# A change to a kernel

A Trainium2 kernel in raw Bass. Each change is traced through the code before it is run; then its result is given, and at the end why.

## The inputs

The reference program's inputs, by name, type and shape:

~~~text
L0_attn_x: float32 [4, 1024, 128]
L0_attn_Wqkv: float32 [128, 384]
L0_attn_Wproj: float32 [128, 128]
L0_ffn_Wg: float32 [128, 512]
L0_ffn_bg: float32 [512]
L0_ffn_Wu: float32 [128, 512]
L0_ffn_bu: float32 [512]
L0_ffn_Wd: float32 [512, 128]
L0_ffn_bd: float32 [128]
L0_ffn_Wq: float32 [128, 512]
L0_ffn_keys: float32 [4, 64, 2, 64]
L0_ffn_down_embed: float32 [512, 128]
L0_ffn_up_embed: float32 [512, 128]
~~~

## The kernel

This version passes the check below. Parts that the changes do not touch are left out, as marked.

~~~python
import numpy as np
import concourse.bass as bass
from concourse import mybir
from contextlib import ExitStack
F32 = mybir.dt.float32
BF16 = mybir.dt.bfloat16
ALU = mybir.AluOpType
ACT = mybir.ActivationFunctionType
AX = mybir.AxisListType
START = 1
B, T, D = 4, 1024, 128
H, DH = 16, 8
F = 512
NEXP, NKEYS, RH, KPH = 512, 64, 4, 8
HALF = D // 2
P = 128
NT = T // P
CHUNK = 512
NC = T // CHUNK
TPC = CHUNK // P
NF = F // P
PAIRS = H // 2
GROUPS = H // 4
XI = NEXP // NKEYS
TERMS = [(0, 0), (0, 1), (1, 0), (0, 2), (1, 1), (2, 0)]
KQ = len(TERMS) * DH
ROWS = P // 2
SCALE = float(DH) ** -0.5
MASKED = -1.0e30
EPS = 1e-5
NCAND = 20
def max_units(st):
    c, half = st // 2, st % 2
    units = []
    for i in range(c * TPC, (c + 1) * TPC):
        for k0 in range(0, P * (i + 1), CHUNK):
            w = min(CHUNK, P * (i + 1) - k0)
            n = max(1, CHUNK // w)
            units += [(i, k0, w, list(range(h + e, h + 2 * n, 2)))
                      for h in range(half * H // 2, (half + 1) * H // 2, 2 * n) for e in range(2)]
    return units
STAGES_A = 2 * NC
EXP_UNITS = []
# ... lines 44 to 47 left out
UNITS = len(EXP_UNITS)
PRODS = UNITS // 4
CHUNK1 = GROUPS * TPC * 4
STAGE_STARTS = [0, CHUNK1 // 2, CHUNK1, (CHUNK1 + UNITS) // 2]
NRING = 4
NSB = 2
def chunk_of(n):
    return int(n >= CHUNK1)
def last_product(c, g):
    return (0, CHUNK1)[c] // 4 + (g + 1) * (c + 1) * TPC - 1
COPIERS = ("scalar", "vector")
COPIED_BY = {k: "scalar" for k in ("negmaxT", "sim", "down", "gate", "yT")}
COPIED_BY.update({k: "vector" for k in ("max", "xT", "qkv", "parts", "up", "experts", "y", "outT")})
SUMS = [("hidden", c, NF - 1) for c in range(NC)] + [("out", c, NF) for c in range(NC)]
NSUM = len(SUMS)
RETRIEVAL = [("sim", 0), ("top", 1.5), ("cand", 2.5), ("best", 3.5), ("dif", 4.3), ("weights", 5),
             ("zsum", 6.2), ("zinv", 7), ("keep", 9), ("inside", 14), ("clip", 15)]
STAGES = [kind for kind, _ in RETRIEVAL]
PREPARE = ("ln", "xn", "xT", "qkv", "split", "parts", "gate", "up")
EARLY = 14
PHASES = [("A", len(max_units(0)) + EARLY, 0.75), ("P", UNITS, 0.85), ("M", 2 * NC * NF, 1.35)]
MAX_BY = [0, 6, 46, 108]
RETRIEVE_AT = [("M", 9.5, 0), ("A", 5, 0), ("P", 4, 0), ("P", 24, 0), ("P", 46, 0), ("P", 68, 2), ("P", 90, 2),
               ("P", 112, 2)]
EXPERTS_AT = (43, 136)
PREP_AT, PREP_STEP = 92, 10
def build_slots():
    slots = {}
    line, now, begin = [], 0.0, {}
    for phase, steps, length in PHASES:
# ... lines 78 to 81 left out
    total = now
    def put(phase, step, *tasks):
        slots.setdefault((phase, step), []).extend(tasks)
    def put_at(time, *tasks):
        time %= total
        _, phase, k = next((e for e in line if e[0] >= time), line[0])
        put(phase, k, *tasks)
# ... lines 89 to 102 left out
    for n, (phase, start, slack) in enumerate(RETRIEVE_AT):
        for kind, after in RETRIEVAL:
# ... lines 105 to 116 left out
    for c in range(NC):
        for g in range(GROUPS):
            at = 4 * (last_product(c, g) + 1) + 2
            put(*(("P", at) if at < UNITS else ("M", 0)), ("ycopy", c, g))
            put(*(("P", at + 3) if at < UNITS else ("M", 1)), ("y", c, g))
    put("P", CHUNK1 + 10, ("yT", 0))
    for e in range(NF + 1):
        put("P", CHUNK1 + 13 + 2 * e, ("out", 0, e))
        put("M", 4 + e // 3, ("out", 1, e))
    put("P", CHUNK1 + 26, ("outT", 0))
    put("M", 3, ("yT", 1))
    put("M", 8, ("outT", 1))
    put("P", PREP_AT - 20, ("ln",))
    for c in range(NC):
        put("P", PREP_AT - 12 + 4 * c, ("xn", c))
        put("P", PREP_AT - 8 + 4 * c, ("xT", c))
    for n in range(NT + 1):
        at = PREP_AT + PREP_STEP * n
        if n >= 1:
            put("P", at - 2, ("split", n - 1))
        if n < NT:
            put("P", at, ("qkv", n))
        if n >= 1:
            put("P", at + 2, ("parts", n - 1))
    for k in range(NC * NF):
        slots.setdefault(("M", k), []).insert(0, ("gate", k // NF, k % NF))
        slots.setdefault(("M", NC * NF + k), []).insert(0, ("up", k // NF, k % NF))
    return slots
SLOTS = build_slots()
ALONE = [("ln",), ("xn", 0), ("xT", 0), ("xn", 1), ("xT", 1)]
for _n in range(NT + 1):
    if _n < NT:
        ALONE.append(("qkv", _n))
    if _n >= 1:
        ALONE += [("split", _n - 1), ("parts", _n - 1)]
def is_next(phase, t):
    return t[0] in PREPARE or phase == "M" and t[0] in STAGES
class Pass:
    def __init__(self, i, j, base=0, copy_base=None):
        self.i, self.j = i, j
        self.base = base
        self.copy_base = copy_base or {r: 0 for r in COPIERS}
        self.steps = [("P", 0, ALONE)] if i is None else []
        for phase, count, _ in PHASES:
            if i is not None or phase == "M":
                self.steps += [(phase, k, [t for t in SLOTS.get((phase, k), [])
                                           if (j if is_next(phase, t) else i) is not None]) for k in range(count)]
        self.order = [t for _, _, tasks in self.steps for t in tasks if t[0] in COPIED_BY]
        self.ring = {t: k for k, t in enumerate(self.order)}
# ... lines 166 to 168 left out
    def batch(self, phase, t):
        return self.j if is_next(phase, t) else self.i
FIRST = Pass(None, 0)
FULL = Pass(0, 1)
def bases(i):
    return len(FIRST.order) + i * len(FULL.order), {r: FIRST.count[r] + i * FULL.count[r] for r in COPIERS}
def loop_pass(i):
    return Pass(i, i + 1, *bases(i))
LAST = Pass(B - 1, None, *bases(B - 1))
class Steps:
    def __init__(self, engine, sem, per_pass):
        self.engine, self.sem, self.per, self.base, self.n, self.first = engine, sem, per_pass, 0, 0, 0
    def begin(self, p):
        if p.i is not None:
            self.first = self.first or self.n
            self.base = self.first + p.i * self.per
        self.n = 0
    def mark(self, ins):
        ins.then_inc(self.sem, 1)
        self.n += 1
        return self.n
    def need(self, n):
        self.engine.wait_ge(self.sem, START + self.base + n)
    def end(self, p):
        if p.i is not None:
            assert self.n == (self.per if p.j is not None else self.per - self.first), (self.n, self.per, self.first)
def build(nc, x, wqkv, wproj, wg, bg, wu, bu, wd, bd, wq, keys, down, up, rope, out):
    ctx = ExitStack()
    with ctx:
        def sb(name, shape, dt=F32):
            return ctx.enter_context(nc.sbuf_tensor(name, shape, dt))
        def sem(name):
            return ctx.enter_context(nc.semaphore(name))
        parts_dram = nc.dram_tensor("parts_scratch", (2, 3, P, T), BF16, kind="Internal").ap()
        negmax_dram = nc.dram_tensor("negmax_scratch", (2, 2, 3, PAIRS // 2, T), BF16, kind="Internal").ap()
        ident = sb("ident", [P, P])
        identb = sb("identb", [P, P], BF16)
        mask_qk = sb("mask_qk", [P, P], BF16)
        mask_kq = sb("mask_kq", [P, P], BF16)
        rope_sb = sb("rope_sb", [P, 2, NT, DH])
        wqkv_sb = sb("wqkv_sb", [P, 3 * D])
        wproj_sb = sb("wproj_sb", [P, D])
        wg_sb = sb("wg_sb", [P, F])
        wu_sb = sb("wu_sb", [P, F])
        wd_sb = sb("wd_sb", [P, NF, D])
        up_sb = sb("up_sb", [P, NF, D])
        downT = sb("downT", [P, NEXP])
        wsim = sb("wsim", [P, 2, RH, NKEYS])
        bg_sb = sb("bg_sb", [P, NF])
        bu_sb = sb("bu_sb", [P, NF])
        bd_sb = sb("bd_sb", [P, 1])
        half_neg = sb("half_neg", [P, NT])
        eps = sb("eps", [P, NT])
        zero_rows = sb("zero_rows", [3, 1, T], BF16)
        carrier = sb("carrier", [P, 1])
        NPT = 3
        pT = sb("pT", [P, NPT, 4, CHUNK])
        wq_sb = pT[:, 0, 0, :].rearrange("p (h a n) -> p h a n", h=RH, a=2)
        keys_sb = pT[0:NKEYS, 0, 1, :].rearrange("p (h a n) -> p h a n", h=RH, a=2)
        down_sb = pT[:, 0, 2, :].rearrange("p (t d) -> p t d", t=NF)
        wqT = sb("wqT", [P, P])
        keysT = sb("keysT", [P, NKEYS])
        xin = sb("xin", [P, NT, D])
        stats = sb("stats", [P, NT, 6])
        meanvar = sb("meanvar", [P, NT, 2])
        vareps = sb("vareps", [P, NT])
        rstd = sb("rstd", [P, NT])
        xn = sb("xn", [P, NT, D])
        xnT_next = sb("xnT_next", [P, T])
        xnT = sb("xnT", [P, T])
        qk = sb("qk", [P, 2, 2 * H, DH])
        rot_a = sb("rot_a", [P, 2, 2 * H, DH])
        rot_b = sb("rot_b", [P, 2, 2 * H, DH])
        rot = sb("rot", [P, 2 * H, DH])
        rest = sb("rest", [P, 2 * D])
        parts = sb("parts", [P, 2, 3, 2 * D], BF16)
        partsT = sb("partsT", [P, 2, 3, T], BF16)
        qs = sb("qs", [P, PAIRS, T], BF16)
        ks = sb("ks", [P, PAIRS, T], BF16)
        VW = (H - 1) * (DH + 1) + 32
        vaug = sb("vaug", [P, NT, VW])
        vaug_next = sb("vaug_next", [P, NT, VW])
# ... lines 251 to 270 left out
        ND = RH * (KPH + XI + NKEYS)
# ... lines 272 to 275 left out
        exz = sb("exz", [P, RH, XI])
        ssum = sb("ssum", [P, RH, XI, NKEYS])
        wsum = sb("wsum", [P, RH, XI * NKEYS])
        coef4 = wsum
        inside = sb("inside", [P, RH])
        inside1 = sb("inside1", [P, 1])
        clipped = sb("clipped", [P, 1])
        coef = sb("coef", [P, TPC, NEXP])
        hidden_sum = sb("hidden_sum", [P, NC, CHUNK])
        oT = sb("oT", [P, CHUNK])
        xres = sb("xres", [P, TPC, D])
        osb = sb("osb", [P, TPC, D])
        sum_bank = ctx.enter_context(nc.psum_tensor("sum_bank", [P, CHUNK], F32))
        ring = ctx.enter_context(nc.psum_tensor("ring", [P, NRING, CHUNK], F32))
        sbank = ctx.enter_context(nc.psum_tensor("sbank", [P, NSB, CHUNK], F32))
        ybank = ctx.enter_context(nc.psum_tensor("ybank", [P, CHUNK], F32))
        ringb = [ring[:, k, :].bitcast(BF16) for k in range(NRING)]
        weights_loaded = sem("weights_loaded")
        consts_made = sem("consts_made")
        pool_setup = sem("pool_setup")
        setup_filled = sem("setup_filled")
        setup_copied = sem("setup_copied")
        x_loaded = sem("x_loaded")
        res_loaded = sem("res_loaded")
        stats_done = sem("stats_done")
        var_ready = sem("var_ready")
        rstd_ready = sem("rstd_ready")
        xn_ready = sem("xn_ready")
        ring_filled = sem("ring_filled")
        ring_copied_scalar = sem("ring_copied_scalar")
        ring_copied_vector = sem("ring_copied_vector")
        ring_copied = {"scalar": ring_copied_scalar, "vector": ring_copied_vector}
        sum_filled = sem("sum_filled")
        sum_read = sem("sum_read")
        qk_copied = sem("qk_copied")
        rot_ready = sem("rot_ready")
        parts_ready = sem("parts_ready")
        parts_stored = sem("parts_stored")
        parts_loaded = sem("parts_loaded")
        xnT_moved = sem("xnT_moved")
        v_moved = sem("v_moved")
        negmax_ready = sem("negmax_ready")
        negmax_stored = sem("negmax_stored")
        negmax_loaded = sem("negmax_loaded")
        scores_filled = sem("scores_filled")
        probs_ready = sem("probs_ready")
        probs_used = sem("probs_used")
        yT4_ready = sem("yT4_ready")
        dif_ready = sem("dif_ready")
        edif_ready = sem("edif_ready")
# ... lines 326 to 331 left out
        out_stored = sem("out_stored")
        pool_steps = sem("pool_steps")
        dve_steps = sem("dve_steps")
        block = ctx.enter_context(nc.Block())
        x_v = x.rearrange("b (n p) d -> b p n d", p=P)
        o_v = out.rearrange("b (n p) d -> b p n d", p=P)
        NLOAD = 15
        NCONST = 11
        NSTACK = (len(TERMS) * 2 + 1) * 2
        SETUP = [downT[:, t * P:(t + 1) * P] for t in range(NF)]
        for h in range(RH):
            SETUP += [wqT[:, :], keysT[:, :], wsim[:, 0, h, :], wsim[:, 1, h, :]]
        def filled(e, p, t):
            e.wait_ge(ring_filled, START + p.base + p.ring[t] + 1)
        def filled_before(e, p, t=None):
            e.wait_ge(ring_filled, START + p.base + (p.ring[t] + 1 if t else 0))
        def copied(e, p, t):
            e.wait_ge(ring_copied[COPIED_BY[t[0]]], START + p.copy_base[COPIED_BY[t[0]]] + p.nth[t])
        def bank_of(p, t):
            return ring[:, p.ring[t] % NRING, :]
        @block.sync
        def _(sp):
            for dst, src in [
                (wqkv_sb[:, :], wqkv), (wproj_sb[:, :], wproj), (wg_sb[:, :], wg), (wu_sb[:, :], wu),
                (wd_sb[:, :, :], wd.rearrange("(t p) c -> p t c", p=P)),
                (up_sb[:, :, :], up.rearrange("(t p) c -> p t c", p=P)),
                (down_sb[:, :, :], down.rearrange("(t p) c -> p t c", p=P)),
                (wq_sb[:, :, 0, :], wq[:, 0:RH * HALF].rearrange("d (h n) -> d h n", h=RH)),
                (wq_sb[:, :, 1, :], wq[:, RH * HALF:].rearrange("d (h n) -> d h n", h=RH)),
                (keys_sb[:, :, :, :], keys.rearrange("h k a n -> k h a n")),
                (bg_sb[:, :], bg.rearrange("(t p) -> p t", p=P)),
                (bu_sb[:, :], bu.rearrange("(t p) -> p t", p=P)),
                (bd_sb[:, :], bd.rearrange("(p a) -> p a", a=1)),
                (rope_sb[:, 0, :, :], rope[0].rearrange("(n p) d -> p n d", p=P)),
                (rope_sb[:, 1, :, :], rope[1].rearrange("(n p) d -> p n d", p=P)),
            ]:
                sp.dma_start(dst, src, allow_slow_non_contiguous=True).then_inc(weights_loaded, 16)
            for s in (x_loaded, res_loaded, parts_stored, parts_loaded, negmax_stored, negmax_loaded,
                      out_stored, xnT_moved, v_moved):
                sp.sem_inc(s, START)
            def load_rows(dst, batch, n0, n1, loaded):
                sp.dma_start(dst, batch[:, :, n0:n1, :].rearrange("b p n d -> (b p) n d")).then_inc(loaded, 16)
            def run(p, rows, next_rows, out_rows):
                i, j = p.i, p.j
                if j is not None:
                    sp.wait_ge(xn_ready, START + j * NT)
                    load_rows(xin[:, :, :], next_rows, 0, NT, x_loaded)
                if i is not None:
                    sp.wait_ge(ring_copied_vector, START + p.copy_base["vector"])
                    load_rows(xres[:, :, :], rows, 0, TPC, res_loaded)
                    for st in range(STAGES_A):
                        c, half = st // 2, st % 2
                        cols = slice(c * CHUNK, (c + 1) * CHUNK)
                        if st == STAGES_A - 1:
                            copied(sp, p, ("outT", 0))
                            sp.dma_start(out_rows[:, :, 0:TPC, :].rearrange("b p n d -> (b p) n d"), osb[:, :, :])\
                                .then_inc(out_stored, 16)
                            load_rows(xres[:, :, :], rows, TPC, NT, res_loaded)
                        copied(sp, p, ("negmaxT", st))
                        sp.dma_start(negmax_dram[half].rearrange("h s j t -> (h s j) t")[:, cols], negmaxT[:, :])\
                            .then_inc(negmax_stored, 16)
                        sp.wait_ge(negmax_stored, START + (i * STAGES_A + st + 1) * 16)
                        for hh in range(2):
                            r = HALF * hh + KQ
                            sp.dma_start(qs[r:r + 3, half * PAIRS // 2:(half + 1) * PAIRS // 2, cols],
                                         negmax_dram[half, hh][:, :, cols]).then_inc(negmax_loaded, 16)
                if j is not None:
                    filled(sp, p, ("qkv", NT - 1))
                    sp.dma_start(xnT[:, :], xnT_next[:, :]).then_inc(xnT_moved, 16)
                    copied(sp, p, ("parts", NT - 1))
                    for s in range(3):
                        for a in range(2):
                            sp.dma_start(parts_dram[a, s], partsT[:, a, s, :]).then_inc(parts_stored, 16)
                    sp.wait_ge(scores_filled, START + j * UNITS)
                    sp.dma_start(qs[KQ:KQ + 3, :, :], zero_rows[:, :, :].to_broadcast([3, PAIRS, T]))\
                        .then_inc(parts_loaded, 16)
                    sp.wait_ge(parts_stored, START + (j + 1) * (6 * 16))
                    for t, pair in enumerate(TERMS):
                        for a, dst in ((0, qs), (1, ks)):
                            for hh in range(2):
                                src = parts_dram[a, pair[a]].rearrange("(j h d) t -> h d j t", h=2, d=DH)[hh]
                                r = HALF * hh + DH * t
                                sp.dma_start(dst[r:r + DH, :, :], src).then_inc(parts_loaded, 16)
                    for hh in range(1, 2):
                        r = HALF * hh + KQ
                        sp.dma_start(qs[r:r + 3, :, :], zero_rows[:, :, :].to_broadcast([3, PAIRS, T])).then_inc(parts_loaded, 16)
                    sp.wait_ge(probs_used, START + j * PRODS)
                    sp.dma_start(vaug[:, :, :], vaug_next[:, :, :]).then_inc(v_moved, 16)
                if i is not None:
                    copied(sp, p, ("outT", 1))
                    sp.dma_start(out_rows[:, :, TPC:NT, :].rearrange("b p n d -> (b p) n d"), osb[:, :, :])\
                        .then_inc(out_stored, 16)
            run(FIRST, None, x_v[0:1], None)
            with sp.Fori(0, B - 1) as i:
                run(loop_pass(i), x_v[bass.ds(i, 1)], x_v[bass.ds(i + 1, 1)], o_v[bass.ds(i, 1)])
            run(LAST, x_v[B - 1:B], None, o_v[B - 1:B])
            sp.wait_ge(out_stored, START + B * NC * 16)
        @block.gpsimd
        def _(pool):
            g = nc.gpsimd
            for m in (ident, identb, mask_qk, mask_kq):
                g.memset(m[:, :], 0.0).then_inc(pool_setup, 1)
            pool.wait_ge(pool_setup, 4)
            for m in (ident, identb):
                g.affine_select(out=m[:, :], in_=m[:, :], pattern=[[-1, P]], compare_op=ALU.not_equal, fill=1.0,
                                base=0, channel_multiplier=1).then_inc(consts_made, 1)
            g.affine_select(out=mask_qk[:, :], in_=mask_qk[:, :], pattern=[[-1, P]], compare_op=ALU.is_ge,
                            fill=MASKED, base=0, channel_multiplier=1).then_inc(consts_made, 1)
            g.affine_select(out=mask_kq[:, :], in_=mask_kq[:, :], pattern=[[1, P]], compare_op=ALU.is_ge,
                            fill=MASKED, base=0, channel_multiplier=-1).then_inc(consts_made, 1)
            g.memset(half_neg[:, :], -0.5).then_inc(consts_made, 1)
            g.memset(eps[:, :], EPS).then_inc(consts_made, 1)
            g.memset(negmax_pad[:, :, :], 0.0).then_inc(consts_made, 1)
            g.memset(ks[:, :, :], 1.0).then_inc(consts_made, 1)
            g.memset(qs[:, :, :], 0.0).then_inc(consts_made, 1)
            g.memset(zero_rows[:, :, :], 0.0).then_inc(consts_made, 1)
            g.memset(vaug_next[:, :, :], 0.0).then_inc(pool_setup, 1)
            pool.wait_ge(pool_setup, 5)
            g.memset(vheads[:, :, :, DH:DH + 1], 1.0).then_inc(consts_made, 1)
            pool.wait_ge(weights_loaded, 16 * NLOAD)
            pool.wait_ge(consts_made, NCONST)
            for s in (var_ready, rstd_ready, rot_ready, pairs_ready, weighed, coef_ready, pool_steps):
                pool.sem_inc(s, START)
            steps = Steps(pool, pool_steps, 3 * NT)
            def task(p, phase, t):
                kind, n, b = t[0], t[-1] if len(t) == 2 else 0, p.batch(phase, t)
                if kind == "ln":
                    pool.wait_ge(stats_done, START + (b + 1) * NT)
                    pool.wait_ge(xn_ready, START + b * NT)
                    g.tensor_tensor(vareps[:, :], meanvar[:, :, 1], eps[:, :], ALU.add).then_inc(var_ready, 1)
                    pool.wait_ge(var_ready, START + b + 1)
                    g.tensor_tensor(rstd[:, :], vareps[:, :], half_neg[:, :], ALU.pow).then_inc(rstd_ready, 1)
                elif kind == "qkv":
                    pool.wait_ge(qk_copied, START + b * NT + n + 1)
                    pool.wait_ge(parts_ready, START + b * NT + max(n - 1, 0))
                    sin = rope_sb[:, 1, n:n + 1, :].rearrange("p o (e t) -> p o e t", t=2)
                    a2 = qk[:, n % 2, :, :].rearrange("p h (e t) -> p h e t", t=2)
                    b2 = rot_b[:, n % 2, :, :].rearrange("p h (e t) -> p h e t", t=2)
                    for e in range(2):
                        g.tensor_tensor(b2[:, :, :, e], a2[:, :, :, 1 - e],
                                        sin[:, :, :, e].to_broadcast([P, 2 * H, DH // 2]), ALU.mult)\
                            .then_inc(rot_ready, 1)
                elif kind == "sim":
                    copied(pool, p, ("sim", n))
                    pool.wait_ge(kept_ready, START + (b * NT + n) * RH)
                    for h in range(RH):
                        g.tensor_tensor(ssum[:, h, :, :],
                                        sim[:, h, 0:XI].unsqueeze(2).to_broadcast([P, XI, NKEYS]),
                                        sim[:, RH + h:RH + h + 1, :].to_broadcast([P, XI, NKEYS]), ALU.add)\
                            .then_inc(pairs_ready, 1)
                elif kind == "zinv":
                    pool.wait_ge(zinv_ready, START + b * NT + n + 1)
                    k = steps.mark(g.tensor_tensor(
                        exz[:, :, :], edif[:, RH * KPH:RH * (KPH + XI)].rearrange("p (h i) -> p h i", h=RH),
                        zinv[:, :].unsqueeze(2).to_broadcast([P, RH, XI]), ALU.mult))
                    steps.need(k)
                    ey = edif[:, RH * (KPH + XI):].rearrange("p (h j) -> p h j", h=RH)
                    for h in range(RH):
                        g.tensor_tensor(wsum[:, h, :].rearrange("p (i j) -> p i j", i=XI),
                                        exz[:, h, :].unsqueeze(2).to_broadcast([P, XI, NKEYS]),
                                        ey[:, h:h + 1, :].to_broadcast([P, XI, NKEYS]), ALU.mult)\
                            .then_inc(weighed, 1)
                elif kind == "clip":
                    pool.wait_ge(kept_ready, START + (b * NT + n + 1) * RH)
                    k = steps.mark(g.tensor_tensor(coef4[:, 0:2, :], coef4[:, 0:2, :], coef4[:, 2:4, :], ALU.add))
                    steps.need(k)
                    filled_before(pool, p, ("experts", n // TPC - 1, NF - 1) if n >= TPC else None)
                    c = n % TPC
                    pool.wait_ge(clipped_ready, START + b * NT + n + 1)
                    k = steps.mark(g.tensor_tensor(coef[:, c, :], coef4[:, 0, :], coef4[:, 1, :], ALU.add))
                    steps.need(k)
                    g.tensor_tensor(coef[:, c, NEXP - 1:NEXP], coef[:, c, NEXP - 1:NEXP], clipped[:, :], ALU.add)\
                        .then_inc(coef_ready, 1)
                    pool.wait_ge(coef_ready, START + b * NT + n + 1)
            def run(p):
                steps.begin(p)
                for phase, k, tasks in p.steps:
                    for t in tasks:
                        task(p, phase, t)
                steps.end(p)
            run(FIRST)
            with pool.Fori(0, B - 1) as i:
                run(loop_pass(i))
            run(LAST)
        @block.scalar
        def _(act):
            a = nc.scalar
            for n, dst in enumerate(SETUP):
                act.wait_ge(setup_filled, n + 1)
                a.activation(dst, sum_bank[:, 0:dst.shape[-1]], ACT.Copy).then_inc(setup_copied, 1)
            act.wait_ge(weights_loaded, 16 * NLOAD)
            act.wait_ge(consts_made, NCONST)
            for s in (yT4_ready, edif_ready, probs_ready, ring_copied_scalar, sum_read):
                act.sem_inc(s, START)
            def task(p, phase, t):
                kind, b = t[0], p.batch(phase, t)
                if t in p.ring and COPIED_BY[kind] == "scalar":
                    filled(act, p, t)
                    bank = bank_of(p, t)
                if kind == "negmaxT":
                    act.wait_ge(negmax_stored, START + (b * STAGES_A + t[1]) * 16)
                    a.activation(negmaxT[:, :], ringb[p.ring[t] % NRING][0:3 * H // 2, 0:CHUNK], ACT.Copy)\
                        .then_inc(ring_copied_scalar, 1)
                elif kind == "sim":
                    n = t[1]
                    act.wait_ge(dif_ready, START + b * NT + n)
                    act.wait_ge(pairs_ready, START + (b * NT + n) * RH)
                    a.activation(sim[:, :, :], bank.rearrange("p (g k) -> p g k", k=NKEYS), ACT.Copy)\
                        .then_inc(ring_copied_scalar, 1)
                elif kind == "weights":
                    n = t[1]
                    act.wait_ge(dif_ready, START + b * NT + n + 1)
                    act.wait_ge(weighed, START + (b * NT + n) * RH)
                    a.activation(edif[:, :], dif[:, :], ACT.Exp).then_inc(edif_ready, 1)
                elif kind == "ycopy":
                    k = t[1] * GROUPS + t[2]
                    act.wait_ge(probs_used, START + b * PRODS + last_product(t[1], t[2]) + 1)
                    filled_before(act, p, ("y", (k - 1) // GROUPS, (k - 1) % GROUPS) if k else None)
                    a.activation(yT4[:, :], ybank[:, :], ACT.Copy).then_inc(yT4_ready, 1)
                elif kind == "down":
                    a.activation(sexp[:, t[1], t[2], :], bank, ACT.Silu).then_inc(ring_copied_scalar, 1)
                elif kind == "gate":
                    _, c, f = t
                    if p.i is not None:
                        act.wait_ge(sum_filled, START + p.i * NSUM + SUMS.index(("out", c, NF)) + 1)
                    a.activation(sgate[:, c, f, :], bank, ACT.Silu, bias=bg_sb[:, f:f + 1])\
                        .then_inc(ring_copied_scalar, 1)
                elif kind == "yT":
                    a.activation(yT[:, :], bank, ACT.Copy).then_inc(ring_copied_scalar, 1)
                elif t in SUMS and kind == "hidden":
                    act.wait_ge(sum_filled, START + b * NSUM + SUMS.index(t) + 1)
                    a.activation(hidden_sum[:, t[1], :], sum_bank[:, :], ACT.Identity, bias=bd_sb[:, 0:1])\
                        .then_inc(sum_read, 1)
            def exponentials(p, n):
                prod, gr, kt, h, q0 = EXP_UNITS[n]
                act.wait_ge(scores_filled, START + p.i * UNITS + n + 1)
                act.wait_ge(probs_used, START + p.i * PRODS + max(prod + 1 - NPT, 0))
                a.activation(pT[:, prod % NPT, h % 4, q0:CHUNK], sbank[:, n % NSB, q0:CHUNK], ACT.Exp,
                             scale=SCALE).then_inc(probs_ready, 1)
            def run(p):
                for phase, k, tasks in p.steps:
                    if phase == "P" and p.i is not None:
                        exponentials(p, k)
                    for t in tasks:
                        task(p, phase, t)
# ... lines 577 to 581 left out
        def _(dve):
            v = nc.vector
            TOP_STEPS = 1 + 2 * RH + 4 + 2 + RH + 2
# ... lines 585 to 589 left out
            def choose(p, phase, t):
                kind, n, b = t[0], t[1], p.batch(phase, t)
                xs, ys = top[:, 0:RH, :], top[:, RH:2 * RH, :]
                def wide(ap, w):
                    return ap.to_broadcast([P, RH, w])
# ... lines 595 to 608 left out
                elif kind == "best":
                    dve.wait_ge(edif_ready, START + b * NT + n)
                    steps.need(steps.n)
                    o = RH * KPH
# ... lines 613 to 623 left out
                elif kind == "zsum":
                    dve.wait_ge(edif_ready, START + b * NT + n + 1)
                    steps.mark(v.tensor_reduce(zsum[:, :],
                                               edif[:, 0:RH * KPH].rearrange("p (h r) -> p h r", h=RH),
# ... lines 628 to 647 left out
            def prepare(p, b, t):
                kind, n = t[0], t[-1]
                if kind == "ln":
                    dve.wait_ge(x_loaded, START + 16 * (b + 1))
                    for n in range(NT):
                        k = steps.mark(v.bn_stats(stats[:, n, :], xin[:, n, :]))
# ... lines 654 to 664 left out
                elif kind == "xT":
                    dve.wait_ge(xnT_moved, START + 16 * b)
                    filled(dve, p, t)
                    v.tensor_copy(xnT_next[:, n * CHUNK:(n + 1) * CHUNK], bank_of(p, t))\
                        .then_inc(ring_copied_vector, 1)
                elif kind == "qkv":
# ... lines 671 to 675 left out
                    steps.mark(v.tensor_tensor(rot_a[:, n % 2, :, :],
                                               src[:, 0:2 * D].rearrange("p (h d) -> p h d", d=DH),
                                               rope_sb[:, 0, n:n + 1, :].to_broadcast([P, 2 * H, DH]), ALU.mult))
                    dve.wait_ge(v_moved, START + 16 * b)
                    v.tensor_copy(vheads[:, n, :, 0:DH], src[:, 2 * D:3 * D].rearrange("p (h d) -> p h d", d=DH))\
                        .then_inc(ring_copied_vector, 1)
# ... lines 682 to 699 left out
                elif kind == "parts":
                    dve.wait_ge(parts_stored, START + b * (6 * 16))
                    filled(dve, p, t)
                    v.tensor_copy(partsT[:, :, :, n * P:(n + 1) * P].rearrange("p a s t -> p (a s) t"),
                                  ringb[p.ring[t] % NRING][:, 0:6 * P].rearrange("p (a t) -> p a t", t=P))\
                        .then_inc(ring_copied_vector, 1)
            def task(p, phase, t):
                kind, b = t[0], p.batch(phase, t)
                if kind in PREPARE:
                    prepare(p, b, t)
                if kind in STAGES:
                    choose(p, phase, t)
                if kind in ("experts", "y", "outT", "up", "max"):
                    filled(dve, p, t)
                    bank = bank_of(p, t)
                if kind == "experts":
                    copied(dve, p, ("down", t[1], t[2]))
                    v.tensor_tensor(gT[:, t[1], t[2], :], bank, sexp[:, t[1], t[2], :], ALU.mult)\
                        .then_inc(ring_copied_vector, 1)
                elif kind == "y":
                    gr = t[2]
                    wv = bank.rearrange("p (n j d) -> p n j d", n=TPC, j=4)
                    before = t[1] * GROUPS + gr - 1
                    if before >= 0:
                        copied(dve, p, ("y", before // GROUPS, before % GROUPS))
                    k = steps.mark(v.reciprocal(yinv[:, :, :], wv[:, :, :, DH]))
                    steps.need(k)
                    v.tensor_tensor(ytm[:, :, 4 * gr:4 * gr + 4, :], wv[:, :, :, 0:DH],
                                    yinv[:, :, :].unsqueeze(3).to_broadcast([P, TPC, 4, DH]), ALU.mult)\
                        .then_inc(ring_copied_vector, 1)
                elif kind == "outT":
                    c = t[1]
                    dve.wait_ge(res_loaded, START + 16 * (b * NC + c + 1))
                    dve.wait_ge(out_stored, START + 16 * (b * NC + c))
                    v.tensor_tensor(osb[:, :, :], bank.rearrange("p (n d) -> p n d", d=D), xres[:, :, :],
                                    ALU.add).then_inc(ring_copied_vector, 1)
                elif t in SUMS and kind == "out":
                    dve.wait_ge(sum_filled, START + b * NSUM + SUMS.index(t) + 1)
                    v.tensor_tensor(oT[:, :], sum_bank[:, :], hidden_sum[:, t[1], :], ALU.add).then_inc(sum_read, 1)
                elif kind == "up":
                    _, c, f = t
                    copied(dve, p, ("gate", c, f))
                    v.scalar_tensor_tensor(out=hT[:, c, f, :], in0=bank, scalar=bu_sb[:, f:f + 1],
                                           in1=sgate[:, c, f, :], op0=ALU.add, op1=ALU.mult)\
                        .then_inc(ring_copied_vector, 1)
                elif kind == "max":
                    it, k0, w, heads = max_units(t[1])[t[2]]
                    v.tensor_reduce(pmax[:, it, k0 // CHUNK, heads[0]:heads[-1] + 1:2],
                                    bank[:, 0:w * len(heads)].rearrange("p (h w) -> p h w", w=w),
                                    axis=AX.X, op=ALU.max).then_inc(ring_copied_vector, 1)
                elif kind == "negate":
                    negated(p, t[1])
# ... lines 752 to 773 left out
            def run(p):
                steps.begin(p)
                for phase, k, tasks in p.steps:
                    for t in tasks:
                        task(p, phase, t)
                steps.end(p)
            run(FIRST)
            with dve.Fori(0, B - 1) as i:
                run(loop_pass(i))
            run(LAST)
        @block.tensor
        def _(pe):
            t_ = nc.tensor
            pe.wait_ge(weights_loaded, 16 * NLOAD)
            pe.wait_ge(consts_made, NCONST)
            n = 0
            def setup_done(ins):
                nonlocal n
                ins.then_inc(setup_filled, 1)
                n += 1
                pe.wait_ge(setup_copied, n)
            for t in range(NF):
                setup_done(t_.transpose(sum_bank[:, 0:P], down_sb[:, t, :], ident[:, :]))
            for h in range(RH):
                setup_done(t_.transpose(sum_bank[:, 0:P], wq_sb[:, h, :, :].rearrange("p a n -> p (a n)"), ident[:, :]))
                setup_done(t_.transpose(sum_bank[:, 0:NKEYS], keys_sb[:, h, :, :].rearrange("k a n -> k (a n)"), ident[0:NKEYS, 0:NKEYS]))
                for s in range(2):
                    r = slice(HALF * s, HALF * (s + 1))
                    setup_done(t_.matmul(sum_bank[:, 0:NKEYS], wqT[r, :], keysT[r, :], start=True, stop=True))
            for s in (ring_filled, sum_filled, scores_filled, probs_used):
                pe.sem_inc(s, START)
            def tokens(c):
                return slice(c * CHUNK, (c + 1) * CHUNK)
            def task(p, phase, t):
                kind, b = t[0], p.batch(phase, t)
                if kind in ("hidden", "out"):
                    c, e = t[1:]
                    last = next(u for u in SUMS if u[:2] == t[:2])
                    if e == 0:
                        pe.wait_ge(sum_read, START + b * NSUM + SUMS.index(last))
                    if t == ("hidden", 0, 0):
                        pe.wait_ge(ring_copied_vector, START + p.copy_base["vector"])
                    if kind == "hidden":
                        pair = (wd_sb[:, e, :], hT[:, c, e, :])
                    elif e == 0:
                        copied(pe, p, ("yT", c))
                        pair = (wproj_sb[:, :], yT[:, :])
                    else:
                        copied(pe, p, ("experts", c, e - 1))
                        pair = (up_sb[:, e - 1, :], gT[:, c, e - 1, :])
                    ins = t_.matmul(sum_bank[:, :], pair[0], pair[1], start=e == 0, stop=t == last)
                    if t == last:
                        ins.then_inc(sum_filled, 1)
                    return
                if t not in p.ring:
# ... lines 829 to 831 left out
                if p.ring[t] < NRING:
                    pe.wait_ge(ring_copied_scalar, START + p.copy_base["scalar"])
                    pe.wait_ge(ring_copied_vector, START + p.copy_base["vector"])
                else:
                    copied(pe, p, p.order[p.ring[t] - NRING])
# ... lines 837 to 840 left out
                if kind == "outT":
                    pe.wait_ge(sum_read, START + b * NSUM + SUMS.index(("out", t[1], NF)) + 1)
                if t == ("gate", 0, 0):
                    pe.wait_ge(xnT_moved, START + 16 * (b + 1))
                if t == ("max", 0, 0):
                    pe.wait_ge(parts_loaded, START + (b + 1) * (NSTACK * 16))
                if kind == "negmaxT":
                    pe.wait_ge(negmax_ready, START + b * STAGES_A + t[1] + 1)
                    for n in range(TPC):
                        ins = t_.transpose(bankb[:, n * P:(n + 1) * P], negmax_pad[:, n, :], identb[:, :])
# ... lines 851 to 857 left out
                elif kind == "y":
                    k = t[1] * GROUPS + t[2]
                    pe.wait_ge(yT4_ready, START + b * NC * GROUPS + k + 1)
                    for n in range(TPC):
                        ins = t_.transpose(bank[:, n * P:(n + 1) * P], yT4[:, n * P:(n + 1) * P], ident[:, :])
# ... lines 863 to 866 left out
                elif kind == "experts":
                    pe.wait_ge(coef_ready, START + b * NT + (t[1] + 1) * TPC)
                    for n in range(TPC):
                        ins = t_.transpose(bank[:, n * P:(n + 1) * P], coef[:, n, t[2] * P:(t[2] + 1) * P],
# ... lines 871 to 874 left out
                elif kind == "xT":
                    pe.wait_ge(xn_ready, START + b * NT + (n + 1) * TPC)
                    for m in range(TPC):
                        ins = t_.transpose(bank[:, m * P:(m + 1) * P], xn[:, n * TPC + m, :], ident[:, :])
# ... lines 879 to 881 left out
                elif kind == "parts":
                    pe.wait_ge(parts_ready, START + b * NT + n + 1)
                    for a in range(2):
                        for s in range(3):
# ... lines 886 to 891 left out
                elif kind == "max":
                    it, k0, w, heads = max_units(t[1])[n]
                    diag = k0 + w == P * (it + 1)
                    for s, h in enumerate(heads):
# ... lines 896 to 898 left out
                        if diag:
                            ins = t_.matmul(bank[:, (s + 1) * w - P:(s + 1) * w], identb[:, :], mask_qk[:, :],
                                            start=False, stop=True)
                ins.then_inc(ring_filled, 1)
            def scores(i, n):
                _, gr, kt, h, q0 = EXP_UNITS[n]
                c = chunk_of(n)
                if n in STAGE_STARTS:
                    pe.wait_ge(negmax_loaded, START + (i * STAGES_A + STAGE_STARTS.index(n) + 1) * 2 * 16)
                pe.wait_ge(probs_ready, START + i * UNITS + max(n - NSB + 1, 0))
                r = slice(HALF * (h % 2), HALF * (h % 2) + ROWS)
                diag = kt >= c * TPC
                ins = t_.matmul(sbank[:, n % NSB, q0:CHUNK], ks[r, h // 2, kt * P:(kt + 1) * P],
                                qs[r, h // 2, c * CHUNK + q0:(c + 1) * CHUNK], start=True, stop=not diag)
                if diag:
                    ins = t_.matmul(sbank[:, n % NSB, q0:q0 + P], identb[:, :], mask_kq[:, :], start=False, stop=True)
                ins.then_inc(scores_filled, 1)
            def values(i, m):
                _, gr, kt, _, q0 = EXP_UNITS[4 * m]
                c = chunk_of(4 * m)
                pe.wait_ge(probs_ready, START + i * UNITS + 4 * (m + 1))
                if m == 0:
                    pe.wait_ge(v_moved, START + 16 * (i + 1))
                if kt == 0:
                    pe.wait_ge(yT4_ready, START + i * NC * GROUPS + c * GROUPS + gr)
                last = kt == (c + 1) * TPC - 1
                for j in range(4):
                    v0 = (4 * gr + j) * (DH + 1)
                    ins = t_.matmul(ybank[32 * j:32 * j + 32, q0:CHUNK], vaug[:, kt, v0:v0 + 32],
                                    pT[:, m % NPT, j, q0:CHUNK], start=kt == 0, stop=last)
                ins.then_inc(probs_used, 1)
            def run(p):
                for phase, k, tasks in p.steps:
                    if phase == "P" and p.i is not None:
                        scores(p.i, k)
                        if k % 4 == 1 and k >= 5:
                            values(p.i, k // 4 - 1)
                    for t in tasks:
                        task(p, phase, t)
                    if phase == "P" and p.i is not None and k == UNITS - 1:
                        values(p.i, PRODS - 1)
            run(FIRST)
            with pe.Fori(0, B - 1) as i:
                run(loop_pass(i))
            run(LAST)
_INS = ['L0_attn_x', 'L0_attn_Wqkv', 'L0_attn_Wproj', 'L0_ffn_Wg', 'L0_ffn_bg', 'L0_ffn_Wu', 'L0_ffn_bu', 'L0_ffn_Wd',
        'L0_ffn_bd', 'L0_ffn_Wq', 'L0_ffn_keys', 'L0_ffn_down_embed', 'L0_ffn_up_embed']
def rope_table():
    inv = np.float32(1.0) / np.float32(10000.0) ** (np.arange(0, DH, 2, dtype=np.float32) / np.float32(DH))
    angle = np.arange(T, dtype=np.float32)[:, None] * inv[None, :].astype(np.float32)
    cos = np.repeat(np.cos(angle), 2, axis=-1)
    sin = np.repeat(np.sin(angle), 2, axis=-1) * np.tile(np.array([-1.0, 1.0], np.float32), DH // 2)
    return np.stack([cos, sin]).astype(np.float32)
def kernel(**inputs):
    import concourse.bacc as bacc
    from concourse.bass_utils import run_bass_kernel_spmd
    nc = bacc.Bacc("TRN2", target_bir_lowering=False, num_devices=1)
    arrays = {f"in_{n}": np.ascontiguousarray(inputs[n]) for n in _INS}
    arrays["rope_table"] = rope_table()
    args = [nc.dram_tensor(n, a.shape, mybir.dt.from_np(a.dtype), kind="ExternalInput").ap()
            for n, a in arrays.items()]
    out = nc.dram_tensor("out_0", (B, T, D), F32, kind="ExternalOutput").ap()
    build(nc, *args, out)
    return run_bass_kernel_spmd(nc, [arrays], core_ids=[0]).results[0]["out_0"]
~~~

## The check

Each version is built for the chip and then run in the instruction-level simulator with its race detector on. The run must end, and the outputs must be finite and agree with the reference within bounds. A version can fail by a data race, a semaphore race, a deadlock, NaN or inf, wrong values, a read of memory that it has not written, or a refusal by the build. The simulator fills memory that was never written with NaN and refuses most reads of bytes that still belong to an earlier tile. The race detector takes semaphore waits and drains, with what follows from them, as order. Queue order serves between TensorE's matmuls and transposes, except in the row-tile case below; on another engine it does not order a compute instruction's write after an earlier compute instruction's read, whatever the distance. It also counts as data races, when nothing orders them, two engines on one PSUM bank and 32-partition quadrant, reads included; two matmuls from different row tiles of one tiling mode into one bank and quadrant; and two Pool instructions in which different Q7 cores both read or both write the same 16 partitions, the cores being counted from each operand's start partition. A wait on an engine's compute instruction covers its earlier compute instructions. Most reads of SBUF or PSUM bytes last written under another tensor's name are refused, padding included.

## Change 1, to the kernel above

~~~diff
--- before.py
+++ after.py
@@ -138,9 +138,8 @@
             put("P", at, ("qkv", n))
         if n >= 1:
             put("P", at + 2, ("parts", n - 1))
-    for k in range(NC * NF):
-        slots.setdefault(("M", k), []).insert(0, ("gate", k // NF, k % NF))
-        slots.setdefault(("M", NC * NF + k), []).insert(0, ("up", k // NF, k % NF))
+    for k, t in enumerate((kind, c, f) for c in range(NC) for kind in ("gate", "up") for f in range(NF)):
+        slots.setdefault(("M", k), []).insert(0, t)
     return slots
 SLOTS = build_slots()
 ALONE = [("ln",), ("xn", 0), ("xT", 0), ("xn", 1), ("xT", 1)]
@@ -219,7 +218,9 @@
         bd_sb = sb("bd_sb", [P, 1])
         half_neg = sb("half_neg", [P, NT])
         eps = sb("eps", [P, NT])
-        zero_rows = sb("zero_rows", [3, 1, T], BF16)
+        NPAD = ROWS - KQ
+        pad_rows = sb("pad_rows", [NPAD, 2, T], BF16)
+        zero_rows = pad_rows[0:3, 0:1, :]
         carrier = sb("carrier", [P, 1])
         NPT = 3
         pT = sb("pT", [P, NPT, 4, CHUNK])
@@ -293,6 +294,7 @@
         weights_loaded = sem("weights_loaded")
         consts_made = sem("consts_made")
         pool_setup = sem("pool_setup")
+        pads_stored = sem("pads_stored")
         setup_filled = sem("setup_filled")
         setup_copied = sem("setup_copied")
         x_loaded = sem("x_loaded")
@@ -351,6 +353,7 @@
             return ring[:, p.ring[t] % NRING, :]
         @block.sync
         def _(sp):
+            sp.dma_start(xin[:, :, :], x_v[0]).then_inc(x_loaded, 16)
             for dst, src in [
                 (wqkv_sb[:, :], wqkv), (wproj_sb[:, :], wproj), (wg_sb[:, :], wg), (wu_sb[:, :], wu),
                 (wd_sb[:, :, :], wd.rearrange("(t p) c -> p t c", p=P)),
@@ -366,14 +369,21 @@
                 (rope_sb[:, 1, :, :], rope[1].rearrange("(n p) d -> p n d", p=P)),
             ]:
                 sp.dma_start(dst, src, allow_slow_non_contiguous=True).then_inc(weights_loaded, 16)
-            for s in (x_loaded, res_loaded, parts_stored, parts_loaded, negmax_stored, negmax_loaded,
+            sp.wait_ge(consts_made, NCONST)
+            for k, dst in ((0, qs), (1, ks)):
+                for hh in range(2):
+                    r = HALF * hh + KQ
+                    sp.dma_start(dst[r:r + NPAD, :, :], pad_rows[:, k:k + 1, :].to_broadcast([NPAD, PAIRS, T]))\
+                        .then_inc(pads_stored, 16)
+            sp.wait_ge(pads_stored, 16 * 4)
+            for s in (res_loaded, parts_stored, parts_loaded, negmax_stored, negmax_loaded,
                       out_stored, xnT_moved, v_moved):
                 sp.sem_inc(s, START)
             def load_rows(dst, batch, n0, n1, loaded):
                 sp.dma_start(dst, batch[:, :, n0:n1, :].rearrange("b p n d -> (b p) n d")).then_inc(loaded, 16)
             def run(p, rows, next_rows, out_rows):
                 i, j = p.i, p.j
-                if j is not None:
+                if i is not None and j is not None:
                     sp.wait_ge(xn_ready, START + j * NT)
                     load_rows(xin[:, :, :], next_rows, 0, NT, x_loaded)
                 if i is not None:
@@ -442,11 +452,9 @@
             g.memset(half_neg[:, :], -0.5).then_inc(consts_made, 1)
             g.memset(eps[:, :], EPS).then_inc(consts_made, 1)
             g.memset(negmax_pad[:, :, :], 0.0).then_inc(consts_made, 1)
-            g.memset(ks[:, :, :], 1.0).then_inc(consts_made, 1)
-            g.memset(qs[:, :, :], 0.0).then_inc(consts_made, 1)
-            g.memset(zero_rows[:, :, :], 0.0).then_inc(consts_made, 1)
-            g.memset(vaug_next[:, :, :], 0.0).then_inc(pool_setup, 1)
-            pool.wait_ge(pool_setup, 5)
+            for k in range(2):
+                g.memset(pad_rows[:, k, :], float(k)).then_inc(consts_made, 1)
+            g.memset(vaug_next[:, :, H * (DH + 1):VW], 0.0).then_inc(consts_made, 1)
             g.memset(vheads[:, :, :, DH:DH + 1], 1.0).then_inc(consts_made, 1)
             pool.wait_ge(weights_loaded, 16 * NLOAD)
             pool.wait_ge(consts_made, NCONST)
@@ -786,20 +794,23 @@
             t_ = nc.tensor
             pe.wait_ge(weights_loaded, 16 * NLOAD)
             pe.wait_ge(consts_made, NCONST)
-            n = 0
-            def setup_done(ins):
-                nonlocal n
+            def setup_step(n):
+                if n > 0:
+                    pe.wait_ge(setup_copied, n)
+                if n < NF:
+                    ins = t_.transpose(sum_bank[:, 0:P], down_sb[:, n, :], ident[:, :])
+                else:
+                    h, k = (n - NF) // 4, (n - NF) % 4
+                    if k == 0:
+                        ins = t_.transpose(sum_bank[:, 0:P], wq_sb[:, h, :, :].rearrange("p a n -> p (a n)"),
+                                           ident[:, :])
+                    elif k == 1:
+                        ins = t_.transpose(sum_bank[:, 0:NKEYS], keys_sb[:, h, :, :].rearrange("k a n -> k (a n)"),
+                                           ident[0:NKEYS, 0:NKEYS])
+                    else:
+                        r = slice(HALF * (k - 2), HALF * (k - 1))
+                        ins = t_.matmul(sum_bank[:, 0:NKEYS], wqT[r, :], keysT[r, :], start=True, stop=True)
                 ins.then_inc(setup_filled, 1)
-                n += 1
-                pe.wait_ge(setup_copied, n)
-            for t in range(NF):
-                setup_done(t_.transpose(sum_bank[:, 0:P], down_sb[:, t, :], ident[:, :]))
-            for h in range(RH):
-                setup_done(t_.transpose(sum_bank[:, 0:P], wq_sb[:, h, :, :].rearrange("p a n -> p (a n)"), ident[:, :]))
-                setup_done(t_.transpose(sum_bank[:, 0:NKEYS], keys_sb[:, h, :, :].rearrange("k a n -> k (a n)"), ident[0:NKEYS, 0:NKEYS]))
-                for s in range(2):
-                    r = slice(HALF * s, HALF * (s + 1))
-                    setup_done(t_.matmul(sum_bank[:, 0:NKEYS], wqT[r, :], keysT[r, :], start=True, stop=True))
             for s in (ring_filled, sum_filled, scores_filled, probs_used):
                 pe.sem_inc(s, START)
             def tokens(c):
@@ -935,6 +946,12 @@
                             values(p.i, k // 4 - 1)
                     for t in tasks:
                         task(p, phase, t)
+                        if p is FIRST and phase == "P" and t in p.ring:
+                            setup_step(p.ring[t])
+                    if p is FIRST and phase == "P":
+                        for n in range(len([t for t in tasks if t in p.ring]), len(SETUP)):
+                            setup_step(n)
+                        pe.wait_ge(setup_copied, len(SETUP))
                     if phase == "P" and p.i is not None and k == UNITS - 1:
                         values(p.i, PRODS - 1)
             run(FIRST)
~~~

### Trace

1. The diff, hunk by hunk.
- `build_slots`: the sixteen M steps now take gate and up alternately by chunk. This touches ring order, `sgate` and `hT`.
- `zero_rows` becomes a view of a new `pad_rows`, [NPAD, 2, T] BF16.
- New semaphore `pads_stored`.
- SP start: the first x load is issued first, with `x_loaded` +16.
- SP after the weights: wait on `consts_made`, four pad DMAs into `qs` and `ks`, wait 64. `x_loaded` leaves the START tuple.
- SP `run`: FIRST no longer loads `xin`.
- Pool: the full memsets of `ks`, `qs` and `zero_rows` go. `pad_rows` is set twice, only the tail of `vaug_next` is zeroed, and the wait on `pool_setup` 5 goes.
- PE: the setup sequence becomes `setup_step(n)`, using `sum_bank`, `setup_filled` and `setup_copied`.
- PE `run`: setup steps are interleaved after FIRST's ring tasks.

2. Gate and up order. With NF = 4 and NC = 2: k = 0..3 is gate chunk 0, 4..7 is up chunk 0, 8..11 is gate chunk 1, 12..15 is up chunk 1. Does each up follow its gate? up (0,0) sits at step 4 and gate (0,0) at step 0. up (1,3) is at 15 and its gate at 11. `copied(dve, p, ("gate", c, f))` therefore names an earlier ring entry. ("gate", 0, 0) is still at M step 0, carrying the `xnT_moved` wait. Where the hidden tasks are placed is partly in left-out lines of `build_slots`.

3. Pads. KQ = 6*8 = 48 and ROWS = 64, so NPAD = 16. The DMAs write rows 48..63 and 112..127 of `qs` (zeros, k = 0) and of `ks` (ones, k = 1). The TERMS loads write rows 0..47 and 64..111. Every row of both halves has a writer. SP waits for `pads_stored` 64 before any later load, and PE's ("max", 0, 0) waits for `parts_loaded` at START + 26*16. The loads count 1 + 24 + 1 = 26 per batch, which agrees. These bytes are ordered before the reads.

4. `consts_made` count. Two identities, two masks, `half_neg`, `eps` and `negmax_pad` make 7; two `pad_rows` memsets make 9; `vaug_next` tail 10; `vheads` 11. NCONST = 11 is met exactly. The memsets of `pad_rows` cover 16 partitions from 0, the share of one Q7 core.

5. `vaug_next`. VW = 15*9 + 32 = 167, and the tail memset writes columns 144..166. Columns 0..143 are 16 heads of 9: column 8 of each from the `vheads` memset, columns 0..7 from the `qkv` copy on VectorE. The definition of `vheads` is left out. If it is the 144-column view its indices imply, then the two memsets are disjoint, so the removed wait on 5 protected nothing that remains.

6. Space. `pad_rows` takes 2*1024*2 = 4096 bytes per partition against 2048 before. Growth is 2 KiB; the total cannot be formed because declarations are left out.

7. The x load. `x_v[0]` is [128, 8, 128], matching `xin`. What value does `x_loaded` reach? The load adds 16. The tuple that added START no longer has `x_loaded`. VectorE's ln still says `dve.wait_ge(x_loaded, START + 16 * (b + 1))`, for b = 0 a threshold of 17. The value available is 16.
The next load is in `loop_pass(0)`, behind `sp.wait_ge(xn_ready, START + j * NT)` with j = 1, thus 9. `xn_ready` counts normalised rows of batch 0, which follow from ln. Is there another printed increment of `x_loaded`? None. So VectorE waits for 17, and SP can supply the second 16 only after VectorE has gone on. That is a cycle, on the printed lines.

8. PE setup. FIRST's P step has ring tasks xT 2, qkv 8, parts 8 = 18, with ring indices 0..17. `setup_step` runs 0..17 after them, then `range(18, 20)` gives 18 and 19. SETUP holds 4 + 16 = 20, so the count is right. `setup_step(n)` waits `setup_copied` n before refilling `sum_bank`, and step 0 has nothing to wait for.

9. What stands before `setup_step(0)`? The task ("xT", 0), with ring index 0. The printed line is `if p.ring[t] < NRING:` then `pe.wait_ge(ring_copied_scalar, START + p.copy_base["scalar"])`. FIRST's copy base is 0, so the threshold is 1.
Who raises `ring_copied_scalar` to 1? ScalarE, by `act.sem_inc(s, START)`, which stands after `for n, dst in enumerate(SETUP): act.wait_ge(setup_filled, n + 1)`. ScalarE's first wait needs `setup_filled` 1, given only by PE's `setup_step(0)`.
PE is held at the threshold of 1 before issuing it. Before the change PE ran all 20 setup steps ahead of `run(FIRST)`, so the increment always came. Now PE waits on ScalarE and ScalarE waits on PE.

10. Could the left-out lines of `task` just above that wait skip it? The printed if/else has no exemption for FIRST, and ("xT", 0) has ring index 0 since `ALONE` places it first among copied tasks. Even were it skipped, xT waits on `xn_ready` START + 4, which the stalled ln in step 7 never supplies. The two cycles are independent.

11. Remaining operands. The transposes and matmuls of `setup_step` have the former shapes: h, k from (n - 4)//4 and %4. Slices for k = 2, 3 are rows 0..63 and 64..127, as before. `zero_rows[:, :, :]` stays a [3, 1, T] view of zeros. The build has no evident objection.

12. Weighing. Pads, constants and task order hold on the printed lines. Two wait cycles do not: PE against ScalarE through `ring_copied_scalar` and `setup_filled`, and VectorE against SP through `x_loaded` at 16 of 17. Both are certain on every schedule and come before any attention work or output. No wrong value can be reached before them. The forecast is that the run stops with engines waiting for ever.

Verdict before the run: it deadlocks (chance of passing: 3 in 100).

### Result

The version deadlocked.

~~~text
DeadlockException: Deadlock detected!
simulate(): machine quiescent with 29 timeline(s) still parked — deadlock:
  core 0 I-3077: parked on SemWait { wait: SyncWait { sync_type: semaphore, id: 106, ant_name: Some("x_loaded"), wait_mode: sem_ge_imm, wait_value: Some(17), wait_reg: None }, receive_overhead_ns: 7 }
  core 0 I-342: parked on SemWait { wait: SyncWait { sync_type: semaphore, id: 108, ant_name: Some("stats_done"), wait_mode: sem_ge_imm, wait_value: Some(9), wait_reg: None }, receive_overhead_ns: 8 }
  core 0 I-6075: parked on SemWait { wait: SyncWait { sync_type: semaphore, id: 113, ant_name: Some("ring_copied_scalar"), wait_mode: sem_ge_imm, wait_value: Some(1), wait_reg: None }, receive_overhead_ns: 12 }
[cut]
~~~

## Trying a fix

Steps 7 and 9 found both cycles. I-3077 is VectorE's ln parked at x_loaded 17, where only 16 arrives; I-6075 is PE parked at ring_copied_scalar 1. I-342, parked at stats_done 9, is Pool's ln waiting on VectorE. Each START must precede its waiter's dependencies.

~~~diff
--- before.py
+++ after.py
@@ -354,4 +354,5 @@
         @block.sync
         def _(sp):
+            sp.sem_inc(x_loaded, START)
             sp.dma_start(xin[:, :, :], x_v[0]).then_inc(x_loaded, 16)
             for dst, src in [
@@ -525,4 +526,5 @@
         def _(act):
             a = nc.scalar
+            act.sem_inc(ring_copied_scalar, START)
             for n, dst in enumerate(SETUP):
                 act.wait_ge(setup_filled, n + 1)
@@ -530,5 +532,5 @@
             act.wait_ge(weights_loaded, 16 * NLOAD)
             act.wait_ge(consts_made, NCONST)
-            for s in (yT4_ready, edif_ready, probs_ready, ring_copied_scalar, sum_read):
+            for s in (yT4_ready, edif_ready, probs_ready, sum_read):
                 act.sem_inc(s, START)
             def task(p, phase, t):
~~~

The first load now brings x_loaded to 17, and ring_copied_scalar reaches 1 before ScalarE waits for setup, so both cycles open. Each START is added exactly once and no SBUF is added. Setup still alternates through sum_bank, apart from the ring banks, and ends before phase M. The remaining risk is a hidden fault in the new gate and up order or in left-out lines; the printed waits appear to order both. Chance of passing: 86 in 100.

The patched version passed the check.

The pass confirms that both waits open, and also that the new gate and up order and the left-out lines, which the forecast held open, hide no fault that the check finds. It was not run on a chip. The patch cures the fault: it only supplies or advances two START increments, adds no wait and gives up neither the early load nor the interleaved setup. No run tested either repair alone.

## Why change 1 failed

The deciding rule is in the code's thresholds and program order: a wait cannot pass if an increment it counts is missing or stands behind something that needs the wait to pass. Before the change, `sem_inc` gave `x_loaded` its START ahead of the load, and TensorE ran all the setup steps before `run(FIRST)`. A chip would hang too: these waits cannot be satisfied there either, and the Trainium skill (Debugging Trainium Hangs) names an unsatisfiable set of semaphore waits as a usual cause of a kernel's hang.

The trace in hindsight. The forecast before the first run was right, and steps 7 and 9 decided it. Recounted and holding: `consts_made` 11, 26 loads per batch, 18 ring tasks plus 2 leftover steps against 20 `SETUP` entries.

Steps 7, 9 and 10 leaned on left-out lines for the absence of another `x_loaded` increment, of an exemption in `task`, and for who advances `xn_ready`; the message settles the first two. Step 5 made its conclusion depend on the unprinted definition of `vheads`, and steps 2 and 6 left task placement and total space open; the patched version keeps those edits and passes.

To carry over. When start-up work is reordered in a kernel whose waits count from an initial offset, check for each semaphore that the offset is still added, and that the engine which adds it does so before any wait of its own that can pass only after another engine has got past a wait needing that offset.
